# A change to a kernel

A Trainium2 kernel in raw Bass. Each change is traced through the code before it is run; then its result is given, and at the end why.

## The inputs

From the reference program:

~~~python
kernel_name = 'mk_cond_resid_d4_seqx_r4_e3e60c'
~~~

The reference program's inputs, by name, type and shape:

~~~text
x: float32 [8, 256, 1024]
itok_B_0_4: int32 [8]
condB_codebook: float32 [8]
itok_B_0_2: int32 [8]
itok_B_0_7: int32 [8]
L0_cond_weight: float32 [1024, 1024]
L0_cond_lora_A: float32 [5, 1024, 32]
L0_cond_lora_B_w: float32 [1024, 32]
L1_cond_weight: float32 [1024, 1024]
L1_cond_scale_log: float32 [1024, 8, 1]
L1_cond_lora_A: float32 [64, 1024]
L1_cond_lora_B: float32 [1024, 64]
L2_cond_W: float32 [1024, 1024]
L2_cond_lora_A: float32 [5, 1024, 32]
L2_cond_lora_B_w: float32 [1024, 32]
L3_cond_W: float32 [1024, 1024]
L3_cond_Wr: float32 [8, 1024]
L3_cond_A: float32 [8, 16, 1024]
L3_cond_B: float32 [8, 1024, 16]
~~~

## The kernel

This version passes the check below. Parts that the changes do not touch are left out, as marked.

~~~python
from contextlib import ExitStack
from math import factorial
import concourse.bass as bass
from concourse import mybir
ALU = mybir.AluOpType
ACT = mybir.ActivationFunctionType
AX = mybir.AxisListType
F32 = mybir.dt.float32
F32R = mybir.dt.float32r
I32 = mybir.dt.int32
U32 = mybir.dt.uint32
P = 128
LOG2E = 1.4426950408889634
LN2_HIGH = 0.693359375
LN2_LOW = -2.12194440054690583e-4
ROUND = 1.5 * (1 << 23)
EXP_TERMS = 8
EXP_LOW, EXP_HIGH = -87.0, 88.0
BANK = 512
class Chain:
    def __init__(self, eng, sem):
        self.eng, self.sem, self.n = eng, sem, 0
    def __call__(self, instruction):
        instruction.then_inc(self.sem, 1)
        self.n = self.n + 1
        self.eng.wait_ge(self.sem, self.n)
def build(nc, x, lab0, codebook, lab2, lab7, W0, A0, B0, W1, scale_log, A1, B1, W2, A2, B2, W3, Wr, A3, B3, out):
    BATCH, SEQ, D = x.shape
    LABELS, _, R = A0.shape
    R1 = A1.shape[0]
    E, RE, _ = A3.shape
    ER = E * RE
    KT = D // P
    G1 = scale_log.shape[1]
    LEVELS = codebook.shape[0]
    TILES = BATCH * SEQ // P
    PER_BATCH = SEQ // P
    C_H, C_LOGIT, C_LOW2 = D, D + ER, D + ER + E
    C_ALL = C_LOW2 + LABELS * R
    NR = ER + E
    assert (D, PER_BATCH, D // G1, ER, KT, LEVELS, R1, R) == (1024, 2, P, P, 8, 8, 64, 32)
    C_A = D + R
    PASSES = 3 * KT + 2
    B2_PASS, U_PASS = KT - 1, 3 * KT
    HALF = KT // 2
    HD = D // 2
    Q = 32
    QUARTERS = P // Q
    SEL_W, EH, EL, E_PITCH = 2 * R, 2 * R, 2 * R + NR, 2 * R + NR + LABELS * R
    E_W = EL
    STEPS = ("M1", "E1", "E2", "M2", "M4", "M6", "M5", "F11", "M7", "F21", "F22", "M3", "F12")
    LEFT = ("A12", "A11", "A21", "A22", "S3", "S2", "S1", "S4")
    SUMS = ("S1", "S3", "S2", "S4")
    COPIES = ("M1", "M6", "M5", "M7")
    OUTS = ("C11", "C21", "C22", "C12")
    def count(b, names, name, ahead=0):
        return b * len(names) + (ahead * len(names) + names.index(name) + 1)
    RIGHT = (("B11", 0), ("B21", 0), ("T4", 0), ("B11", 1), ("B21", 1), ("T4", 1), ("B11", 2), ("B21", 2), ("T4", 2),
             ("B11", 3), ("T2", 0), ("T1", 0), ("T2", 1), ("T1", 1), ("T2", 2), ("T1", 2), ("B21", 3), ("T4", 3),
             ("T2", 3), ("T1", 3), ("T3", 0), ("T3", 1), ("T3", 2), ("T3", 3), ("B22", 0), ("B22", 1), ("B22", 2),
             ("B22", 3))
    def right_count(op, k):
        return RIGHT.index((op, k)) + 1
    def sum_count(op, k):
        return k + 1 if op == "T1" else HALF + 3 * k + ("T2", "T3", "T4").index(op) + 1
    def thirds(width):
        part = -(-width // 6) * 2 if width < C_ALL else BANK
        return [(n * part, min(width, (n + 1) * part)) for n in range(3)]
    def pass_of(t):
        return t if t < B2_PASS else t + 1 if t < 3 * KT - 1 else t + 2
    def splits(t):
        return t + 1 if t <= 2 * KT else t + 2
    with ExitStack() as ctx:
        def sb(name, shape, dt=F32):
            return ctx.enter_context(nc.sbuf_tensor(name, shape, dt))
        def sem(name):
            return ctx.enter_context(nc.semaphore(name))
# ... lines 78 to 90 left out
        def place(name, at, shape, dt=F32):
            with ExitStack() as spot:
                if at:
                    spot.enter_context(nc.sbuf_tensor(f"{name}_at", [P, at // 4], F32))
                return spot.enter_context(nc.sbuf_tensor(name, shape, dt))
        T_LO = 42240
# ... lines 97 to 121 left out
        def second(w, k):
            return w[:, HALF + k, 0:HD]
        def operand(op, k):
            return {"B11": cm[:, k, 0:HD], "B21": cm[:, HALF + k, 0:HD], "B22": cm[:, HALF + k, HD:D],
                    "T1": t1[:, k], "T2": t2[:, k], "T3": cm[:, k, HD:D], "T4": t4[:, k]}[op]
        def right_lo(op, k):
            return {"B11": cm_lo[:, k, 0:HD], "B21": cm_lo[:, HALF + k, 0:HD], "B22": cm_lo[:, HALF + k, HD:D],
                    "T1": t1_lo[:, k], "T2": t2_lo[:, k], "T3": cm_lo[:, k, HD:D], "T4": t4_lo[:, k]}[op]
        RH_A, RH_B = ("T2", "T1", "T3", "B22"), ("B11", "B21", "T4")
        def right_hi(op, k):
            return rh_b[:, k, RH_B.index(op)] if op in RH_B else rh_a[:, k, RH_A.index(op)]
        xr = [place("xr0", 137984, [P, KT, P]), place("xr1", 146176, [P, KT, P])]
        left_hi = place("left_hi", 171008, [P, 4, HALF, P], F32R)
        left_lo = place("left_lo", 179200, [P, 4, HALF, P], F32R)
        RAW = {"A11": xr[0][:, 0:HALF], "A12": xr[0][:, HALF:KT], "A21": xr[1][:, 0:HALF], "A22": xr[1][:, HALF:KT],
               "S2": xr[0][:, 0:HALF], "S4": xr[0][:, HALF:KT], "S3": xr[1][:, 0:HALF], "S1": xr[1][:, HALF:KT]}
        SLOT = {"A11": 0, "S3": 0, "A12": 1, "S1": 1, "A21": 2, "S2": 2, "A22": 3, "S4": 3}
        parts = [place(f"part{i}", (142080, 144128, 150272, 152320)[i], [P, HD]) for i in range(4)]
        PART_OF = {"M1": 0, "M6": 1, "M5": 2, "M7": 3, "C11": 0, "C12": 1, "C22": 2, "C21": 3}
        a0_raw = place("a0_raw", 154368, [P, KT, LABELS * R])
        sel_raw = place("sel_raw", 159488, [P, KT, 2 * R])
        c_hi, c_lo = place("c_hi", 161536, [P, LABELS * R], F32R), place("c_lo", 162176, [2 * R, LABELS * R], F32R)
        x_st = place("x_st", 195584, [P, D])
        b3_raw = place("b3_raw", 196608, [P, KT, E, RE])
        b3_f, b3_lo = place("b3_f", 199680, [P, D]), place("b3_lo", 199680, [P, D], F32R)
        b3_hi = place("b3_hi", 32768, [P, D], F32R)
        vb_hi, vb_lo = place("vb_hi", 73216, [P, C_LOW2], F32R), place("vb_lo", 77856, [P, C_LOW2], F32R)
        tsel_h, tsel_l = place("tsel_h", 36864, [P, P], F32R), place("tsel_l", 37376, [P, P], F32R)
        vm = [place(f"vm{h}", 37888 + 512 * h, [P, P], F32R) for h in range(2)]
        hgt_h = [place(f"hgt_h{h}", 38912 + 512 * h, [P, P], F32R) for h in range(2)]
        hgt_l = [place(f"hgt_l{h}", 39936 + 512 * h, [P, P], F32R) for h in range(2)]
# ... lines 153 to 155 left out
        top_i = place("top_i", 83392, [P, 8], U32)
        def row(n, rows=slice(0, P), width=D):
            return a_t[rows, n, 0:width]
        a3_st, wr_st, b1_st, b2_st, a1_st = row(6), row(7, slice(0, E)), row(5), row(4, width=KT * R), row(3)
        b1_dup = b1_st.rearrange("p (k u r) -> p k u r", k=KT, u=2)
        b2_raw = b2_st.rearrange("p (k r) -> p k r", k=KT)
        acc = ctx.enter_context(nc.psum_tensor("acc", [P, 2, 3 * BANK], F32))
        aux = ctx.enter_context(nc.psum_tensor("aux", [P, 2 * BANK], F32))
        BANKS = {"X": acc[:, 0, 0:BANK], "E1": acc[:, 0, BANK:BANK + E_W], "Y": acc[:, 0, 2 * BANK:3 * BANK],
                 "W": acc[:, 1, 0:BANK], "Z": acc[:, 1, BANK:2 * BANK], "E2": acc[:, 1, 2 * BANK:2 * BANK + E_W]}
        E_BANK = (BANKS["E1"], BANKS["E2"])
        def aux_at(h, n):
            return aux[:, h * BANK + n * P:h * BANK + (n + 1) * P]
# ... lines 169 to 175 left out
        out_done = [sem(f"out_done{i}") for i in range(4)]
# ... lines 177 to 204 left out
        b3_t, b3_copied, b3_hd, b3_done = sem("b3_t"), sem("b3_copied"), sem("b3_hd"), sem("b3_done")
        bp_part = sem("bp_part")
        bp_added = sem("bp_added")
        vb_hd, vb_done, vb_zero = sem("vb_hd"), sem("vb_done"), sem("vb_zero")
        zeroed, eyed = sem("zeroed"), sem("eyed")
        c_last = sem("c_last")
        t_sum = sem("t_sum")
        r_hd, r_split = sem("r_hd"), sem("r_split")
        e_hd, e_split = sem("e_hd"), sem("e_split")
        sel_ready, tsel_ready = sem("sel_ready"), sem("tsel_ready")
        x_tr = sem("x_tr")
        l_sum, l_hd, l_split = sem("l_sum"), sem("l_hd"), sem("l_split")
        step_done = sem("step_done")
        part_copied = sem("part_copied")
        out_ready = sem("out_ready")
# ... lines 220 to 225 left out
        GLINKS = 10
        WARM, BRIDGE = 14, 16
        E_FIRST, SEL_FIRST = 4, 4
        x_rows = x.rearrange("b s d -> (b s) d")
        out_rows = out.rearrange("b s d -> (b s) d")
        def slices(w):
            return w.rearrange("(k p) i -> p k i", p=P)
        WRITTEN = (tuple(range(KT)), tuple(range(KT)), tuple(reversed(range(KT))))
        def table_count(stage, k):
            return KT * stage + WRITTEN[stage].index(k) + 1
        def read_order(p):
            if p == 2 * KT:
                return tuple(reversed(range(KT)))
            if p == 2 * KT + 1:
                return tuple(reversed(range(KT - 1))) + (KT - 1,)
            return tuple(range(KT))
        def wait_used(eng, p, k):
            at = read_order(p).index(k)
            if at < KT - 1:
                eng.wait_ge(h_used, (KT - 1) * p + at + 1)
            else:
                eng.wait_ge(acc_done, p + 1)
        def a_block(m, ks=slice(0, KT)):
            return a_t[:, ks, 0:D].rearrange("p k (a f) -> p k a f", a=QUARTERS)[:, :, :, bass.ds(m * Q, Q)]
        def quartered(w):
            return w.rearrange("p k (a q) -> p k a q", a=QUARTERS)
        def pair_schedule(eng, pair):
            pair(0, True, True)
            with eng.Fori(1, BATCH - 1) as b:
                pair(b, False, True)
            pair(BATCH - 1, False, False)
        a3_tiles = [(k, min(KT, k + 3)) for k in range(0, KT, 3)]
        def w3_at(k):
            return acc[:, 1, 0:D] if k % 2 else aux[:, :]
        def a3_at(bank, k0, k1):
            return acc[:, min(bank, 1), 2 * BANK:2 * BANK + (k1 - k0) * NR].rearrange("p (k c) -> p k c", k=k1 - k0)
        block = ctx.enter_context(nc.Block())
        @block.sync
        def _(sp):
            def load_w2(t):
                if t >= 2:
                    sp.wait_ge(w_split, splits(t - 2))
                sp.dma_start(w_st[:, t % 2], slices(W2)[:, :, t * P:(t + 1) * P]).then_inc(w_in[t % 2], 16)
            def load_w1(n):
                sp.dma_start(row(n), W1[n * P:(n + 1) * P, :]).then_inc(w1_in[n], 16)
# ... lines 271 to 319 left out
            def load_x(row):
                for a in range(QUARTERS):
                    f0 = a * (D // QUARTERS)
                    sp.dma_start(x_st[a * Q:(a + 1) * Q].rearrange("r (c f) -> r c f", c=QUARTERS),
                                 x_rows[bass.ds(row, P), f0:f0 + D // QUARTERS].rearrange("(c r) f -> r c f", r=Q)
                                 ).then_inc(x_in, 16)
            def store(b, name):
                rows, c0 = b * (2 * P) + (0, P)[name[1] == "2"], (0, HD)[name[2] == "2"]
                sp.wait_ge(out_ready, count(b, OUTS, name))
                sp.dma_start(out_rows[bass.ds(rows, P), c0:c0 + HD],
                             parts[PART_OF[name]][:]).then_inc(out_done[PART_OF[name]], 16)
            sp.wait_ge(b3_t, 1)
            sp.wait_ge(w_split, splits(3 * KT - 1))
            load_x(0)
            sp.wait_ge(x_tr, 2)
            load_x(P)
            sp.wait_ge(x_tr, 4)
            load_x(2 * P)
            def pair_io(b, ahead):
                if ahead > 0:
                    sp.wait_ge(x_tr, b * 4 + 6)
                    load_x(b * (2 * P) + 3 * P)
                store(b, "C11")
                if ahead > 1:
                    sp.wait_ge(x_tr, b * 4 + 8)
                    load_x(b * (2 * P) + 4 * P)
                store(b, "C21")
                store(b, "C22")
                store(b, "C12")
            with sp.Fori(0, BATCH - 2) as b:
                pair_io(b, 2)
            pair_io(BATCH - 2, 1)
            pair_io(BATCH - 1, 0)
            for i in range(4):
                sp.wait_ge(out_done[i], 16 * BATCH)
        @block.gpsimd
        def _(pool):
            def add_eye(tile, m):
                return pool.tensor_tensor(tile[:, m, :], tile[:, m, :], ident[:], ALU.add)
            pool.memset(ident[:], 0.0).then_inc(made, 1)
            pool.wait_ge(made, 1)
# ... lines 361 to 366 left out
            def eye_w2(t):
                pool.wait_ge(w_in[t % 2], 16 * (t // 2 + 1))
                add_eye(w_st[:, t % 2], t).then_inc(w_eye, 1)
            def eye_delta(n):
                pool.wait_ge(v_ready, n + 1)
                at = ldelta[n % 2][:, n * P:(n + 1) * P]
                pool.tensor_tensor(at, at, ident[:], ALU.add).then_inc(ld_eye, 1)
            def eye_w0(k):
                pool.wait_ge(w0_in[k], 32)
                at = w0_raw[:, k, k * P:(k + 1) * P]
                pool.tensor_tensor(at, at, ident[:], ALU.add).then_inc(w0_eye, 1)
            for k in range(KT):
                pool.wait_ge(w3_in[k], 16)
# ... lines 380 to 393 left out
            def label(which, b):
                return pool.value_load(labu[0:1, bass.ds(b + which * BATCH, 1)], min_val=0, max_val=LABELS - 1)
            def select(c, label_, src, c0, ks):
                pool.tensor_copy(sel_raw[:, ks, c:c + R], src[:, ks, bass.ds(label_ * R + c0, R)]).then_inc(sel_ready, 1)
            def select_both(l0, l2, ks=slice(0, KT)):
                select(0, l0, a0_raw, 0, ks)
                select(R, l2, ce, EL, ks)
            def twice(ap, rows):
                return ap.unsqueeze(1).to_broadcast([rows, 2, ap.shape[-1]])
            def mixer(l2):
                for ts, c, rows in ((tsel_h, c_hi, P), (tsel_l, c_lo, 2 * R)):
                    pool.tensor_copy(ts[0:rows].rearrange("p (u c) -> p u c", u=2)[:, :, R:2 * R],
                                     twice(c[0:rows, bass.ds(l2 * R, R)], rows)).then_inc(tsel_ready, 1)
            def left_sum(dst, a, b, op):
                pool.tensor_tensor(RAW[dst], RAW[a], RAW[b], op).then_inc(l_sum, 1)
            def left_sums(b):
                pool.wait_ge(l_split, count(b, LEFT, "A22"))
                pool.sem_inc(room_seen, 1)
                left_sum("S1", "A21", "A22", ALU.add)
                left_sum("S3", "A11", "A21", ALU.subtract)
                pool.wait_ge(l_sum, count(b, SUMS, "S1"))
                pool.sem_inc(room_seen, 1)
                left_sum("S2", "S1", "A11", ALU.subtract)
                pool.wait_ge(l_sum, count(b, SUMS, "S2"))
                pool.sem_inc(room_seen, 1)
                left_sum("S4", "A12", "S2", ALU.subtract)
# ... lines 420 to 448 left out
        def _(act):
            act.sem_inc(acc_free, 2)
            def w_high(t, src, dst=None):
                dst = w_hi[:, t % 2] if dst is None else dst
                act.copy(dst, src).then_inc(w_hi_done, 1)
            def w2_high(t):
                act.wait_ge(w_eye, t + 1)
                w_high(t, w_st[:, t % 2])
# ... lines 457 to 473 left out
            def copy_delta(n):
                act.wait_ge(ld_done, n + 1)
                if n >= 2:
                    act.wait_ge(w1e_done, n - 1)
                act.copy(ldelta[n % 2][:], aux[:, :]).then_inc(ld_ready, 1)
            def normalise(n):
                act.wait_ge(v_ready, n + 1)
                act.wait_ge(tables, 1)
                for gr in range(G1):
                    at = a_t[:, n, gr * P:(gr + 1) * P]
                    act.activation(at, at, ACT.Copy, scale=rscale[:, n, gr:gr + 1]).then_inc(n_ready, 1)
            def evacuate(dst, slot, row0, rows, width):
                parts = thirds(width)
                part = parts[0][1]
                banks = acc[row0:row0 + rows, slot, :].rearrange("p (n c) -> p n c", n=3)
                even = 3 if width == 3 * part else 2
                last = act.copy(dst[:, 0:even * part].rearrange("p (n c) -> p n c", n=even), banks[:, 0:even, 0:part])
                if even == 2:
                    last.then_inc(acc_part, 1)
                    last = act.copy(dst[:, 2 * part:width], banks[:, 2, 0:width - 2 * part])
                last.then_inc(acc_free, 1)
            def w2_step(t):
                act.wait_ge(acc_done, pass_of(t - 2) + 1)
                w2_high(t)
            def w1_high(n):
                act.wait_ge(w1_t, n + 1)
                act.wait_ge(acc_done, pass_of(KT + n - 2) + 1)
                w_high(n, aux[:, :].rearrange("p (k o) -> p k o", k=KT))
            def out_g(m):
                p = pass_of(m)
                act.wait_ge(acc_done, p + 1)
                evacuate(g[:, m, :], p % 2, 0, P, C_LOW2)
            def out_a(n):
                p = pass_of(KT + n)
                act.wait_ge(acc_done, p + 1)
                evacuate(a_t[:, n, :], p % 2, 0, P, C_A)
            def w0_high(k):
                act.wait_ge(w0_eye, k + 1)
                wait_used(act, KT, k)
                act.copy(hg_hi[:, k, 0:C_A], w0_raw[:, k, 0:C_A]).then_inc(split_hi, 1)
# ... lines 514 to 564 left out
            def a_high(t):
                act.wait_ge(acc_done, t)
                w_high(t, a_block(t - 2 * KT), quartered(w_hi[:, t % 2]))
# ... lines 568 to 582 left out
            def out_c(m, slot):
                act.copy(cm[:, m, :], acc[:, slot, 0:D]).then_inc(acc_part, 1)
                act.copy(ce[:, m, EH:], acc[:, slot, 2 * BANK:2 * BANK + E_PITCH - EH]).then_inc(acc_free, 1)
# ... lines 586 to 593 left out
            def left_high(b, name, ahead=0):
                if name[0] == "A":
                    act.wait_ge(x_tr, b * 4 + (ahead * 4 + ("A11", "A12", "A21", "A22").index(name) + 1))
                else:
                    act.wait_ge(l_sum, count(b, SUMS, name))
                act.copy(left_hi[:, SLOT[name]], RAW[name]).then_inc(l_hd, 1)
            def right_high(op, k):
                if op[0] == "T":
                    act.wait_ge(t_sum, sum_count(op, k))
                act.copy(right_hi(op, k), operand(op, k)).then_inc(r_hd, 1)
            def others_high(ks):
                act.copy(e_hi[:, ks, EH:], ce[:, ks, EH:EL]).then_inc(e_hd, 1)
            def sel_high(ks=slice(0, KT)):
                act.copy(e_hi[:, ks, 0:EH], sel_raw[:, ks, :]).then_inc(e_hd, 1)
# ... lines 608 to 651 left out
            def vb_high(half):
                act.copy(vb_hi[half * 2 * R:(half + 1) * 2 * R, :], bp[:, 0:C_LOW2]).then_inc(vb_hd, 1)
            def pair(b, first, ahead):
                def done(name):
                    act.wait_ge(step_done, count(b, STEPS, name))
                def copy_part(name, bank):
                    done(name)
                    if not first:
                        act.wait_ge(out_done[PART_OF[name]], b * 16)
                    act.copy(parts[PART_OF[name]][:], BANKS[bank]).then_inc(part_copied, 1)
                def v_high(h):
                    act.wait_ge(v_tr, b * 2 + (h + 1))
                    act.copy(vt[:], aux_at(h, 0)).then_inc(v_hd, 1)
                def m_high(h):
                    act.wait_ge(mix_done, b * 2 + (h + 1))
                    act.copy(vm[h][:], aux_at(h, 1)).then_inc(m_hd, 1)
                def g_high(h):
                    act.wait_ge(g_tr, b * 2 + (h + 1))
                    act.copy(hgt_h[h][:], aux_at(h, 2)).then_inc(g_hd, 1)
                def exponential(h):
                    act.wait_ge(d_ready, b * 2 + (h + 1))
                    act.activation(gate[:, 24:25], gate[:, 25:26], ACT.Exp).then_inc(e_ready, 1)
# ... lines 674 to 696 left out
                if first:
                    act.copy(b3_hi[:], b3_f[:]).then_inc(b3_hd, 1)
                exponential(1)
                g_high(0)
# ... lines 701 to 704 left out
                    for k in range(HALF):
                        right_high("B22", k)
                if ahead:
                    act.wait_ge(sel_ready, b * 2 + (SEL_FIRST + 2))
                    sel_high()
                copy_part("M5", "Z")
                if ahead:
                    left_high(b, "A12", 1)
                g_high(1)
                copy_part("M7", "X")
                if ahead:
                    left_high(b, "A11", 1)
                    left_high(b, "A21", 1)
                    done("M3")
                    left_high(b, "A22", 1)
            pair_schedule(act, pair)
        @block.vector
        def _(dve):
            link = Chain(dve, dve_chain)
            def w_low(t, src, count, dst=None, high=None):
                dst, high = (w_lo[:, t % 2], w_hi[:, t % 2]) if dst is None else (dst, high)
                dve.wait_ge(w_hi_done, count)
                dve.tensor_tensor(dst, src, high.bitcast(F32), ALU.subtract).then_inc(w_split, 1)
            def w2_low(t):
                w_low(t, w_st[:, t % 2], t + 1)
            for k in range(KT):
# ... lines 731 to 735 left out
                if k in (0, 1):
                    for bank in ((0, 1), (2,))[k]:
                        k0, k1 = a3_tiles[bank]
                        dve.wait_ge(a3_hd, bank + 1)
                        dve.tensor_tensor(hg_lo[:, k0:k1, C_H:C_LOW2], a3_at(bank, k0, k1),
                                          hg_hi[:, k0:k1, C_H:C_LOW2].bitcast(F32), ALU.subtract).then_inc(a3_done, 1)
# ... lines 742 to 757 left out
            def th(j):
                return thr[:, j:j + 1]
# ... lines 760 to 794 left out
            def split_b2():
                dve.wait_ge(b2_hd, 1)
                dve.scalar_tensor_tensor(out=bs[:, :, R:], in0=b2_raw, scalar=0.5, in1=bs[:, :, 0:R].bitcast(F32),
                                         op0=ALU.mult, op1=ALU.subtract).then_inc(b2_done, 1)
# ... lines 799 to 812 left out
            def add_delta(x):
                dve.wait_ge(w1_in[x], 16)
                dve.wait_ge(ld_ready, x + 1)
                dve.tensor_tensor(row(x), row(x), ldelta[x % 2][:], ALU.add).then_inc(v_ready, 1)
            def add_bp(rows, slot, psum_rows, width):
                for bank, (c0, c1) in enumerate(thirds(width)):
                    last = dve.tensor_tensor(bp[rows, c0:c1], acc[psum_rows, slot, bank * BANK:bank * BANK + c1 - c0],
                                             bp[rows, c0:c1], ALU.add)
                    if bank < 2:
                        last.then_inc(bp_part, 1)
                last.then_inc(bp_added, 1)
            def w1_low(n):
                w_low(n, aux[:, :].rearrange("p (k o) -> p k o", k=KT), KT + n + 1)
            def w0_low(k):
                dve.wait_ge(split_hi, KT + k + 1)
                dve.tensor_tensor(hg_lo[:, k, 0:C_A], w0_raw[:, k, 0:C_A], hg_hi[:, k, 0:C_A].bitcast(F32),
                                  ALU.subtract).then_inc(h_ready, 1)
# ... lines 830 to 885 left out
            w1_low(7)
            def a_low(ks, count):
                w_low(0, a_block(0, ks), count, quartered(w_lo[:, 0, ks]), quartered(w_hi[:, 0, ks]))
            a_low(slice(0, KT - 1), 2 * KT + 1)
# ... lines 890 to 902 left out
            with dve.Fori(0, KT // 2 - 1) as i:
                for h in range(2):
                    m = i * 2 + h
                    w_low(h, a_block(m + 2), m + (2 * KT + 4), quartered(w_lo[:, h]), quartered(w_hi[:, h]))
            def add_or_take(dst, a, b, op, sem_):
                dve.tensor_tensor(dst, a, b, op).then_inc(sem_, 1)
            def right_sums(k):
                dve.wait_ge(t_sum, sum_count("T1", k))
                add_or_take(t2[:, k], operand("B22", k), t1[:, k], ALU.subtract, t_sum)
                add_or_take(operand("T3", k), operand("B22", k), operand("T3", k), ALU.subtract, t_sum)
                dve.wait_ge(t_sum, sum_count("T2", k))
                add_or_take(t4[:, k], operand("B21", k), t2[:, k], ALU.subtract, t_sum)
            def right_low(op, k):
                dve.wait_ge(r_hd, right_count(op, k))
                dve.tensor_tensor(right_lo(op, k), operand(op, k), right_hi(op, k).bitcast(F32),
                                  ALU.subtract).then_inc(r_split, 1)
            def others_low(ks, n):
                dve.wait_ge(e_hd, n)
                dve.tensor_tensor(e_lo[:, ks, EH:EL], ce[:, ks, EH:EL], e_hi[:, ks, EH:].bitcast(F32),
                                  ALU.subtract).then_inc(e_split, 1)
            def sel_low(n, ks=slice(0, KT)):
                dve.wait_ge(e_hd, n)
                dve.tensor_tensor(e_lo[:, ks, 0:EH], sel_raw[:, ks, :], e_hi[:, ks, 0:EH].bitcast(F32),
                                  ALU.subtract).then_inc(e_split, 1)
            def x_turn(b, h, ahead=0):
                dve.wait_ge(x_in, b * (32 * QUARTERS) + 16 * QUARTERS * (2 * ahead + h + 1))
                for half in range(2):
                    ks = slice(half * HALF, (half + 1) * HALF)
                    dve.transpose(xr[h].rearrange("p k (c r) -> p c k r", r=Q)[:, :, ks].bitcast(U32),
                                  x_st[:].rearrange("p (c k q) -> p c k q", c=QUARTERS, q=Q)[:, :, ks].bitcast(U32)
                                  ).then_inc(x_tr, 1)
            def left_low(b, name, ahead=0):
                dve.wait_ge(l_hd, count(b, LEFT, name, ahead))
                dve.tensor_tensor(left_lo[:, SLOT[name]], RAW[name], left_hi[:, SLOT[name]].bitcast(F32),
                                  ALU.subtract).then_inc(l_split, 1)
            def left_sums(b):
                dve.wait_ge(x_tr, b * 4 + 4)
                add_or_take(RAW["S1"], RAW["A21"], RAW["A22"], ALU.add, l_sum)
                add_or_take(RAW["S3"], RAW["A11"], RAW["A21"], ALU.subtract, l_sum)
                dve.wait_ge(l_sum, count(b, SUMS, "S1"))
                add_or_take(RAW["S2"], RAW["S1"], RAW["A11"], ALU.subtract, l_sum)
                dve.wait_ge(l_sum, count(b, SUMS, "S2"))
                add_or_take(RAW["S4"], RAW["A12"], RAW["S2"], ALU.subtract, l_sum)
            for k in range(HALF):
                dve.wait_ge(acc_free, 2 + 2 * KT + 2 + k)
                add_or_take(t1[:, k], cm[:, k, HD:D], cm[:, k, 0:HD], ALU.subtract, t_sum)
            for k in range(2):
                dve.wait_ge(acc_free, 2 + 2 * KT + 2 + HALF + k)
                right_sums(k)
            for lead in (R, 3 * R):
                rows = slice(lead, lead + R)
                dve.tensor_copy(c_hi[rows, :].rearrange("p (l c) -> p l c", l=LABELS),
                                ident[rows, rows].unsqueeze(1).to_broadcast([R, LABELS, R])).then_inc(vb_done, 1)
            dve.memset(c_lo[R:2 * R].bitcast(F32), 0.0).then_inc(vb_done, 1)
            dve.wait_ge(acc_done, 3 * KT)
            x_turn(0, 0)
            left_low(0, "A12")
            left_low(0, "A11")
            dve.wait_ge(acc_free, 2 + 3 * KT)
            right_sums(2)
            x_turn(0, 1)
            left_low(0, "A21")
            left_low(0, "A22")
            left_sums(0)
            dve.wait_ge(acc_free, 2 + U_PASS + 1)
            add_bp(slice(0, R), 0, slice(0, R), C_ALL)
            for k in range(3):
# ... lines 970 to 988 left out
            def pair(b, first, ahead):
                def done(name):
                    dve.wait_ge(step_done, count(b, STEPS, name))
                def v_copy(h):
                    done(("E1", "E2")[h])
                    dve.tensor_copy(v_sb[:], E_BANK[h][:, 0:EH].unsqueeze(1).to_broadcast([P, 2, 2 * R])).then_inc(v_out, 1)
                def v_low(h):
                    dve.wait_ge(v_hd, b * 2 + (h + 1))
                    dve.tensor_tensor(vt[2 * R:], aux_at(h, 0)[2 * R:], vt[2 * R:].bitcast(F32),
                                      ALU.subtract).then_inc(v_split, 1)
                def m_low(h):
                    dve.wait_ge(m_hd, b * 2 + (h + 1))
                    dve.tensor_tensor(vm[h][2 * R:], aux_at(h, 1)[2 * R:], vm[h][2 * R:].bitcast(F32),
                                      ALU.subtract).then_inc(m_split, 1)
                def g_low(h):
                    dve.wait_ge(g_hd, b * 2 + (h + 1))
                    dve.tensor_tensor(hgt_l[h][:], aux_at(h, 2), hgt_h[h][:].bitcast(F32),
                                      ALU.subtract).then_inc(g_split, 1)
                lg, top, idx, g0, g1 = (gate[:, 8 * n:8 * n + 8] for n in (0, 1, 2, 4, 5))
                def best_two(h):
                    link.n = b * (2 * GLINKS) + (base + h * GLINKS)
                    dve.wait_ge(r_done, b * 2 + (h + 1))
                    link(dve.tensor_tensor(lg, E_BANK[h][:, EH + ER:EL], bias7[:, b, :], ALU.add))
                    dve.sem_inc(logits_seen, 1)
                    link(dve.max(top, lg))
                    dve.tensor_tensor(gate[:, 25:26], gate[:, 9:10], gate[:, 8:9], ALU.subtract).then_inc(d_ready, 1)
                    link(dve.max_index(top_i[:], top, lg))
                    link(dve.tensor_copy(idx[:, 0:2], top_i[:, 0:2]))
                def gated(h):
                    dve.wait_ge(e_ready, b * 2 + (h + 1))
                    link(dve.tensor_scalar(gate[:, 26:27], gate[:, 24:25], 1.0, 0.5, ALU.add, ALU.mult))
                    link(dve.reciprocal(gate[:, 27:28], gate[:, 26:27]))
                    link(dve.tensor_scalar(gate[:, 28:29], gate[:, 27:28], gate[:, 24:25], None, ALU.mult))
                    link(dve.tensor_scalar(g0, iota_f[:], idx[:, 0:1], gate[:, 27:28], ALU.is_equal, ALU.mult))
                    link(dve.tensor_scalar(g1, iota_f[:], idx[:, 1:2], gate[:, 28:29], ALU.is_equal, ALU.mult))
                    link(dve.tensor_tensor(g0, g0, g1, ALU.add))
                    if h == 1:
                        dve.wait_ge(g_tr, b * 2 + 1)
                    dve.tensor_tensor(hg[:], E_BANK[h][:, EH:EH + ER].rearrange("p (e r) -> p e r", e=E),
                                      g0.unsqueeze(2).to_broadcast([P, E, RE]), ALU.mult).then_inc(hg_ready, 1)
                def out(name, bank, step, copied):
                    done(step)
                    dve.wait_ge(part_copied, count(b, COPIES, copied))
                    part = parts[PART_OF[name]][:]
                    dve.tensor_tensor(part, BANKS[bank], part, ALU.add).then_inc(out_ready, 1)
                v_copy(0)
                left_low(b, "S3")
                if first:
                    right_low("T4", 3)
                v_low(0)
                if first:
# ... lines 1040 to 1049 left out
                m_low(1)
                gated(0)
                if first:
                    right_low("T1", 3)
                left_low(b, "S1")
                best_two(1)
                left_low(b, "S4")
                gated(1)
                if first:
                    dve.wait_ge(b3_hd, 1)
                    dve.tensor_tensor(b3_lo[:], b3_f[:], b3_hi[:].bitcast(F32), ALU.subtract).then_inc(b3_done, 1)
                g_low(0)
                if first:
                    for k in range(HALF):
                        right_low("T3", k)
                if ahead:
                    x_turn(b, 0, 1)
                    sel_low(b + (E_FIRST + 1))
                out("C11", "Y", "F11", "M1")
                if ahead:
                    left_low(b, "A12", 1)
                g_low(1)
                if first:
                    for k in range(HALF):
                        right_low("B22", k)
                if ahead:
                    x_turn(b, 1, 1)
                    left_low(b, "A11", 1)
                out("C21", "W", "F21", "M7")
                if ahead:
                    left_low(b, "A21", 1)
                out("C22", "X", "F22", "M5")
                if ahead:
                    left_low(b, "A22", 1)
                out("C12", "Z", "F12", "M6")
            base = link.n
            pair_schedule(dve, pair)
        @block.tensor
        def _(pe):
            def turn_tile(dst, src):
                return pe.transpose(dst, src, ident[0:src.shape[0], 0:src.shape[0]])
            TABLES = ((hg_hi, hg_lo), (hg_hi, hg_lo), (hc_hi, hc_lo))
            WIDTHS = (C_LOW2, C_A, C_ALL)
            def tile_of(stage, k, at, slot, pairs, banks=(0, 1, 2)):
                pe.wait_ge(h_ready, table_count(stage, k))
                if stage == 2:
                    pe.wait_ge(a2_done, WRITTEN[2].index(k) + 1)
                for n, (a, b) in enumerate(pairs):
                    for bank in banks:
                        c0, c1 = thirds(WIDTHS[stage])[bank]
                        last = pe.matmul(acc[0:a.shape[-1], slot, bank * BANK:bank * BANK + c1 - c0],
                                         a[:, k, :], b[:, k, c0:c1], start=(at == 0 and n == 0),
                                         stop=(at == KT - 1 and n == len(pairs) - 1), skip_group_check=True)
                if 2 in banks:
                    last.then_inc(h_used if at < KT - 1 else acc_done, 1)
            def three_pairs(stage, h):
                hi, lo = TABLES[stage]
                return (w_hi[:, h], hi), (w_hi[:, h], lo), (w_lo[:, h], hi)
            def small_pass(stage, p):
                hi, lo = TABLES[stage]
                for at, k in enumerate(read_order(p)):
                    tile_of(stage, k, at, p % 2, ((bs, hi), (bs[:, :, 0:R], lo)))
            def turn_w3(k):
                pe.wait_ge(w3_eye, k + 1)
                if k >= 2:
                    pe.wait_ge(h_ready, k - 1)
                for n in range(KT):
                    last = turn_tile(w3_at(k)[:, n * P:(n + 1) * P], g[:, n, k * P:(k + 1) * P])
                last.then_inc(w3_t, 1)
# ... lines 1119 to 1122 left out
            def turn_a3(tiles):
                for c0, c1, st in ((0, ER, a3_st), (ER, NR, wr_st)):
                    for bank in tiles:
                        k0, k1 = a3_tiles[bank]
                        for k in range(k0, k1):
                            last = turn_tile(a3_at(bank, k0, k1)[:, k - k0, c0:c1], st[:, k * P:(k + 1) * P])
                last.then_inc(a3_t, 1)
# ... lines 1130 to 1167 left out
            def turn_w1(n):
                pe.wait_ge(w1e_done, n + 1)
                if n in (0, 2, 4):
                    pe.wait_ge(ld_ready, 6 + n // 2)
                else:
                    pe.wait_ge(w_split, splits(KT + n - 1))
                for k in range(KT):
                    last = turn_tile(aux[:, k * P:(k + 1) * P], a_t[:, n, k * P:(k + 1) * P])
                last.then_inc(w1_t, 1)
            DELTA_FIRST = {3: 2, 4: 3, 5: 4, 7: 5}
            DELTA_AT = {(1, 1): 0, (1, 6): 1, (10, 0): 6, (12, 0): 7}
            TURN_W1_AT = {p: (5 if p in (KT + 2, KT + 4) else 3) for p in range(KT, 2 * KT)}
            def one_pass(stage, p, t):
                pe.wait_ge(w_split, splits(t))
                pe.wait_ge(acc_free, p + 1)
                for at, k in enumerate(read_order(p)):
                    if (p, at) in DELTA_AT:
                        delta(DELTA_AT[p, at])
                    if TURN_W1_AT.get(p) == at:
                        turn_w1(p - KT)
                    if at == KT - 1 and p == 2 * KT + 1:
                        pe.wait_ge(w_split, splits(t) + 1)
                    tile_of(stage, k, at, p % 2, three_pairs(stage, t % 2))
# ... lines 1191 to 1217 left out
            one_pass(2, 3 * KT + 1, 3 * KT - 1)
            def three(dst, a, b, start=False, stop=False):
                (ah, al), (bh, bl) = a, b
                for n, (p, q) in enumerate(((ah, bh), (ah, bl), (al, bh))):
                    last = pe.matmul(dst, p, q, start=start and n == 0, stop=stop and n == 2, skip_group_check=True)
                return last
            def pair(b, first, ahead):
                def product(bank, name, op, ks, start=False):
                    slot = SLOT[name]
                    for k in ks:
                        if first:
                            pe.wait_ge(r_split, right_count(op, k))
                        last = three(BANKS[bank], (left_hi[:, slot, k, :], left_lo[:, slot, k, :]),
                                     (right_hi(op, k), right_lo(op, k)), start=start and k == 0)
                    return last
                def others(h, ks):
                    for k in ks:
                        if first:
                            pe.wait_ge(e_split, 2 if k < KT - 1 else E_FIRST)
                        slot = SLOT[(("A11", "A12"), ("A21", "A22"))[h][k // HALF]]
                        last = three(E_BANK[h], (left_hi[:, slot, k % HALF, :], left_lo[:, slot, k % HALF, :]),
                                     (e_hi[:, k, :], e_lo[:, k, 0:E_W]), start=k == 0)
                    return last
                def finish(bank, h, half):
                    cols = slice(half * HD, (half + 1) * HD)
                    pe.matmul(BANKS[bank], vm[h][:], vb_hi[:, cols], start=False, stop=False, skip_group_check=True)
                    pe.matmul(BANKS[bank], vm[h][:], vb_lo[:, cols], start=False, stop=False, skip_group_check=True)
                    three(BANKS[bank], (hgt_h[h][:], hgt_l[h][:]), (b3_hi[:, cols], b3_lo[:, cols]),
                          stop=True).then_inc(step_done, 1)
                def turn_v(h):
                    pe.wait_ge(v_out, b * 2 + (h + 1))
                    turn_tile(aux_at(h, 0), v_sb[:].rearrange("p u c -> p (u c)")).then_inc(v_tr, 1)
                def mix(h):
                    pe.wait_ge(v_split, b * 2 + (h + 1))
                    pe.wait_ge(tsel_ready, b * 2 + 2)
                    pe.matmul(aux_at(h, 1), tsel_h[:], vt[:], start=True, stop=False, skip_group_check=True)
                    pe.matmul(aux_at(h, 1), tsel_l[:], vt[:], start=False, stop=True,
                              skip_group_check=True).then_inc(mix_done, 1)
                def correct_others(h):
                    pe.wait_ge(m_split, b * 2 + (h + 1))
                    if first:
                        pe.wait_ge(vb_hd, 4)
                        pe.wait_ge(vb_done, 5)
                        pe.wait_ge(vb_zero, 1)
                    at = E_BANK[h][:, EH:EL]
                    pe.matmul(at, vm[h][:], vb_hi[:, D:C_LOW2], start=False, stop=False, skip_group_check=True)
                    pe.matmul(at, vm[h][:], vb_lo[:, D:C_LOW2], start=False, stop=True,
                              skip_group_check=True).then_inc(r_done, 1)
                def turn_g(h):
                    pe.wait_ge(hg_ready, b * 2 + (h + 1))
                    turn_tile(aux_at(h, 2), hg[:].rearrange("p e r -> p (e r)")).then_inc(g_tr, 1)
                def wait_left(name):
                    pe.wait_ge(l_split, count(b, LEFT, name))
                def wait_out(name):
                    if not first:
                        pe.wait_ge(out_ready, b * len(OUTS) + (OUTS.index(name) + 1 - len(OUTS)))
# ... lines 1274 to 1304 left out
                mix(1)
                product("W", "A22", "T4", range(1, HALF)).then_inc(step_done, 1)
                correct_others(1)
                wait_left("S2")
                pe.wait_ge(part_copied, count(b, COPIES, "M1"))
                product("X", "S2", "T2", range(3))
                turn_g(0)
                product("X", "S2", "T2", range(3, HALF)).then_inc(step_done, 1)
                wait_left("S1")
                wait_out("C12")
                product("Z", "S1", "T1", range(HALF), start=True).then_inc(step_done, 1)
                pe.wait_ge(g_split, b * 2 + 1)
                if first:
                    pe.wait_ge(b3_done, 1)
                finish("Y", 0, 0)
                pe.wait_ge(part_copied, count(b, COPIES, "M6"))
                product("X", "S3", "T3", range(1))
                turn_g(1)
                product("X", "S3", "T3", range(1, HALF)).then_inc(step_done, 1)
                pe.wait_ge(g_split, b * 2 + 2)
                finish("W", 1, 0)
                pe.wait_ge(part_copied, count(b, COPIES, "M7"))
                finish("X", 1, 1)
                wait_left("S4")
                pe.wait_ge(part_copied, count(b, COPIES, "M5"))
                product("Z", "S4", "B22", range(HALF)).then_inc(step_done, 1)
                finish("Z", 0, 1)
            pair_schedule(pe, pair)
    return nc
_INS = ['x', 'itok_B_0_4', 'condB_codebook', 'itok_B_0_2', 'itok_B_0_7', 'L0_cond_weight', 'L0_cond_lora_A',
        'L0_cond_lora_B_w', 'L1_cond_weight', 'L1_cond_scale_log', 'L1_cond_lora_A', 'L1_cond_lora_B',
        'L2_cond_W', 'L2_cond_lora_A', 'L2_cond_lora_B_w', 'L3_cond_W', 'L3_cond_Wr', 'L3_cond_A', 'L3_cond_B']
def kernel(**inputs):
# ... lines 1338 to 1343 left out
    for name in _INS:
        a = _np.ascontiguousarray(inputs[name])
        arrays[f"in_{name}_dram"] = a
        args.append(nc.dram_tensor(f"in_{name}_dram", a.shape, _mybir.dt.from_np(a.dtype), kind="ExternalInput").ap())
    shape = inputs['x'].shape
    args.append(nc.dram_tensor("out_0_dram", shape, _mybir.dt.float32, kind="ExternalOutput").ap())
# ... lines 1350 to 1353 left out
~~~

## The check

Each version is built for the chip and then run in the instruction-level simulator with its race detector on. The run must end, and the outputs must be finite and agree with the reference within bounds. A version can fail by a data race, a semaphore race, a deadlock, NaN or inf, wrong values, a read of memory that it has not written, or a refusal by the build. The simulator fills memory that was never written with NaN and refuses most reads of bytes that still belong to an earlier tile.

## Change 1, to the kernel above

~~~diff
--- before.py
+++ after.py
@@ -62,7 +62,7 @@
     def right_count(op, k):
         return RIGHT.index((op, k)) + 1
     def sum_count(op, k):
-        return k + 1 if op == "T1" else HALF + 3 * k + ("T2", "T3", "T4").index(op) + 1
+        return k + 1 if op == "T1" else HALF + 3 * k + ("T2", "T4", "T3").index(op) + 1
     def thirds(width):
         part = -(-width // 6) * 2 if width < C_ALL else BANK
         return [(n * part, min(width, (n + 1) * part)) for n in range(3)]
@@ -137,6 +137,7 @@
                "S2": xr[0][:, 0:HALF], "S4": xr[0][:, HALF:KT], "S3": xr[1][:, 0:HALF], "S1": xr[1][:, HALF:KT]}
         SLOT = {"A11": 0, "S3": 0, "A12": 1, "S1": 1, "A21": 2, "S2": 2, "A22": 3, "S4": 3}
         parts = [place(f"part{i}", (142080, 144128, 150272, 152320)[i], [P, HD]) for i in range(4)]
+        HALVES = (slice(0, HD // 2), slice(HD // 2, HD))
         PART_OF = {"M1": 0, "M6": 1, "M5": 2, "M7": 3, "C11": 0, "C12": 1, "C22": 2, "C21": 3}
         a0_raw = place("a0_raw", 154368, [P, KT, LABELS * R])
         sel_raw = place("sel_raw", 159488, [P, KT, 2 * R])
@@ -323,11 +324,11 @@
                     sp.dma_start(x_st[a * Q:(a + 1) * Q].rearrange("r (c f) -> r c f", c=QUARTERS),
                                  x_rows[bass.ds(row, P), f0:f0 + D // QUARTERS].rearrange("(c r) f -> r c f", r=Q)
                                  ).then_inc(x_in, 16)
-            def store(b, name):
+            def store(b, name, c=slice(0, HD), after=0):
                 rows, c0 = b * (2 * P) + (0, P)[name[1] == "2"], (0, HD)[name[2] == "2"]
-                sp.wait_ge(out_ready, count(b, OUTS, name))
-                sp.dma_start(out_rows[bass.ds(rows, P), c0:c0 + HD],
-                             parts[PART_OF[name]][:]).then_inc(out_done[PART_OF[name]], 16)
+                sp.wait_ge(out_ready, count(b, OUTS, name) + after)
+                sp.dma_start(out_rows[bass.ds(rows, P), c0 + c.start:c0 + c.stop],
+                             parts[PART_OF[name]][:, c]).then_inc(out_done[PART_OF[name]], 16)
             sp.wait_ge(b3_t, 1)
             sp.wait_ge(w_split, splits(3 * KT - 1))
             load_x(0)
@@ -345,13 +346,17 @@
                     load_x(b * (2 * P) + 4 * P)
                 store(b, "C21")
                 store(b, "C22")
-                store(b, "C12")
+                if ahead > 0:
+                    store(b, "C12")
+                else:
+                    for n, c in enumerate(HALVES):
+                        store(b, "C12", c, n)
             with sp.Fori(0, BATCH - 2) as b:
                 pair_io(b, 2)
             pair_io(BATCH - 2, 1)
             pair_io(BATCH - 1, 0)
             for i in range(4):
-                sp.wait_ge(out_done[i], 16 * BATCH)
+                sp.wait_ge(out_done[i], 16 * (BATCH + (i == PART_OF["C12"])))
         @block.gpsimd
         def _(pool):
             def add_eye(tile, m):
@@ -708,9 +713,12 @@
                     act.wait_ge(sel_ready, b * 2 + (SEL_FIRST + 2))
                     sel_high()
                 copy_part("M5", "Z")
+                if first:
+                    g_high(1)
                 if ahead:
                     left_high(b, "A12", 1)
-                g_high(1)
+                if not first:
+                    g_high(1)
                 copy_part("M7", "X")
                 if ahead:
                     left_high(b, "A11", 1)
@@ -909,9 +917,10 @@
             def right_sums(k):
                 dve.wait_ge(t_sum, sum_count("T1", k))
                 add_or_take(t2[:, k], operand("B22", k), t1[:, k], ALU.subtract, t_sum)
-                add_or_take(operand("T3", k), operand("B22", k), operand("T3", k), ALU.subtract, t_sum)
                 dve.wait_ge(t_sum, sum_count("T2", k))
                 add_or_take(t4[:, k], operand("B21", k), t2[:, k], ALU.subtract, t_sum)
+            def third_sum(k):
+                add_or_take(operand("T3", k), operand("B22", k), operand("T3", k), ALU.subtract, t_sum)
             def right_low(op, k):
                 dve.wait_ge(r_hd, right_count(op, k))
                 dve.tensor_tensor(right_lo(op, k), operand(op, k), right_hi(op, k).bitcast(F32),
@@ -949,6 +958,7 @@
             for k in range(2):
                 dve.wait_ge(acc_free, 2 + 2 * KT + 2 + HALF + k)
                 right_sums(k)
+                third_sum(k)
             for lead in (R, 3 * R):
                 rows = slice(lead, lead + R)
                 dve.tensor_copy(c_hi[rows, :].rearrange("p (l c) -> p l c", l=LABELS),
@@ -960,6 +970,7 @@
             left_low(0, "A11")
             dve.wait_ge(acc_free, 2 + 3 * KT)
             right_sums(2)
+            third_sum(2)
             x_turn(0, 1)
             left_low(0, "A21")
             left_low(0, "A22")
@@ -1026,11 +1037,11 @@
                         dve.wait_ge(g_tr, b * 2 + 1)
                     dve.tensor_tensor(hg[:], E_BANK[h][:, EH:EH + ER].rearrange("p (e r) -> p e r", e=E),
                                       g0.unsqueeze(2).to_broadcast([P, E, RE]), ALU.mult).then_inc(hg_ready, 1)
-                def out(name, bank, step, copied):
+                def out(name, bank, step, copied, c=slice(0, HD)):
                     done(step)
                     dve.wait_ge(part_copied, count(b, COPIES, copied))
-                    part = parts[PART_OF[name]][:]
-                    dve.tensor_tensor(part, BANKS[bank], part, ALU.add).then_inc(out_ready, 1)
+                    part = parts[PART_OF[name]][:, c]
+                    dve.tensor_tensor(part, BANKS[bank][:, c], part, ALU.add).then_inc(out_ready, 1)
                 v_copy(0)
                 left_low(b, "S3")
                 if first:
@@ -1053,22 +1064,27 @@
                     right_low("T1", 3)
                 left_low(b, "S1")
                 best_two(1)
-                left_low(b, "S4")
+                if not first:
+                    left_low(b, "S4")
                 gated(1)
+                g_low(0)
                 if first:
                     dve.wait_ge(b3_hd, 1)
                     dve.tensor_tensor(b3_lo[:], b3_f[:], b3_hi[:].bitcast(F32), ALU.subtract).then_inc(b3_done, 1)
-                g_low(0)
-                if first:
+                    third_sum(3)
                     for k in range(HALF):
                         right_low("T3", k)
+                    g_low(1)
+                    left_low(b, "S4")
+                    dve.wait_ge(l_split, count(b, LEFT, "S4"))
                 if ahead:
                     x_turn(b, 0, 1)
                     sel_low(b + (E_FIRST + 1))
                 out("C11", "Y", "F11", "M1")
                 if ahead:
                     left_low(b, "A12", 1)
-                g_low(1)
+                if not first:
+                    g_low(1)
                 if first:
                     for k in range(HALF):
                         right_low("B22", k)
@@ -1081,7 +1097,11 @@
                 out("C22", "X", "F22", "M5")
                 if ahead:
                     left_low(b, "A22", 1)
-                out("C12", "Z", "F12", "M6")
+                if ahead:
+                    out("C12", "Z", "F12", "M6")
+                else:
+                    out("C12", "Z", "M3", "M6", HALVES[0])
+                    out("C12", "Z", "F12", "M6", HALVES[1])
             base = link.n
             pair_schedule(dve, pair)
         @block.tensor
@@ -1222,13 +1242,13 @@
                     last = pe.matmul(dst, p, q, start=start and n == 0, stop=stop and n == 2, skip_group_check=True)
                 return last
             def pair(b, first, ahead):
-                def product(bank, name, op, ks, start=False):
+                def product(bank, name, op, ks, start=False, c=slice(0, HD)):
                     slot = SLOT[name]
                     for k in ks:
                         if first:
                             pe.wait_ge(r_split, right_count(op, k))
-                        last = three(BANKS[bank], (left_hi[:, slot, k, :], left_lo[:, slot, k, :]),
-                                     (right_hi(op, k), right_lo(op, k)), start=start and k == 0)
+                        last = three(BANKS[bank][:, c], (left_hi[:, slot, k, :], left_lo[:, slot, k, :]),
+                                     (right_hi(op, k)[:, c], right_lo(op, k)[:, c]), start=start and k == 0)
                     return last
                 def others(h, ks):
                     for k in ks:
@@ -1238,11 +1258,11 @@
                         last = three(E_BANK[h], (left_hi[:, slot, k % HALF, :], left_lo[:, slot, k % HALF, :]),
                                      (e_hi[:, k, :], e_lo[:, k, 0:E_W]), start=k == 0)
                     return last
-                def finish(bank, h, half):
-                    cols = slice(half * HD, (half + 1) * HD)
-                    pe.matmul(BANKS[bank], vm[h][:], vb_hi[:, cols], start=False, stop=False, skip_group_check=True)
-                    pe.matmul(BANKS[bank], vm[h][:], vb_lo[:, cols], start=False, stop=False, skip_group_check=True)
-                    three(BANKS[bank], (hgt_h[h][:], hgt_l[h][:]), (b3_hi[:, cols], b3_lo[:, cols]),
+                def finish(bank, h, half, c=slice(0, HD)):
+                    cols, at = slice(half * HD + c.start, half * HD + c.stop), BANKS[bank][:, c]
+                    pe.matmul(at, vm[h][:], vb_hi[:, cols], start=False, stop=False, skip_group_check=True)
+                    pe.matmul(at, vm[h][:], vb_lo[:, cols], start=False, stop=False, skip_group_check=True)
+                    three(at, (hgt_h[h][:], hgt_l[h][:]), (b3_hi[:, cols], b3_lo[:, cols]),
                           stop=True).then_inc(step_done, 1)
                 def turn_v(h):
                     pe.wait_ge(v_out, b * 2 + (h + 1))
@@ -1327,8 +1347,13 @@
                 finish("X", 1, 1)
                 wait_left("S4")
                 pe.wait_ge(part_copied, count(b, COPIES, "M5"))
-                product("Z", "S4", "B22", range(HALF)).then_inc(step_done, 1)
-                finish("Z", 0, 1)
+                if ahead:
+                    product("Z", "S4", "B22", range(HALF)).then_inc(step_done, 1)
+                    finish("Z", 0, 1)
+                else:
+                    for c in HALVES:
+                        product("Z", "S4", "B22", range(HALF), c=c)
+                        finish("Z", 0, 1, c)
             pair_schedule(pe, pair)
     return nc
 _INS = ['x', 'itok_B_0_4', 'condB_codebook', 'itok_B_0_2', 'itok_B_0_7', 'L0_cond_weight', 'L0_cond_lora_A',
~~~

### Trace

1. Hunks in order.
 - `sum_count`: the order of T2, T3, T4 within a `k` becomes T2, T4, T3 (semaphore `t_sum`).
 - `HALVES`: two column slices, 0:256 and 256:512.
 - `store`: column slice and `after` (`out_ready`, `out_done`, `parts`); the last pair stores C12 in two pieces, and the final wait for `out_done[1]` grows by 16.
 - ACT: in the first pair `g_high(1)` moves before `left_high(b, "A12", 1)`.
 - DVE: T3 is split off as `third_sum`, called after `right_sums` for k = 0, 1, 2; k = 3 moves into the first pair.
 - DVE `out`: column slice of `parts` and the bank.
 - DVE first pair: `left_low` S4, `g_low(0)`, `g_low(1)` move; a wait on `l_split` is added.
 - DVE last pair: C12 in two halves, waiting for "M3" and "F12".
 - PE: `product` and `finish` take columns; in the last pair Z is computed as two column halves (PSUM bank Z, `step_done`).

2. `t_sum` counts. T1 gives 1 to 4. For k = 0: T2 is 4+0+1 = 5, T4 6, T3 7, matching `right_sums(0)` then `third_sum(0)`. For k = 1: 8, 9, 10; k = 2: 11, 12, 13. For k = 3: T2 14, T4 15, and `third_sum(3)` 16. The call of `right_sums(3)` lies in left-out lines, but its function no longer emits T3, so T4 is 15 if T3 of k = 3 comes last, as printed. `right_high("T4", 3)` needs 15 and cannot depend on the late T3. The counts agree.

3. Does the late T3 deadlock? ACT's `right_high("T3", 3)` waits for 16, while DVE reaches `third_sum(3)` only after `dve.wait_ge(b3_hd, 1)`. ACT must therefore copy `b3_hi` before its T3 splits. That call is not printed. `right_high("B22", k)` stands inside an `if first:` after the left-out lines 701 to 704, and `RIGHT` puts T3 directly before B22, so a place after `g_high(0)` is consistent. If the T3 calls stood earlier, this would hang; the printed lines do not show that. This remains a small risk.

4. Is the T3 operand still intact? `operand("T3", 3)` is `cm[:, 3, HD:D]`, read for T1 long before. B22 for k = 3 is `cm[:, 7, HD:D]`, which `right_low("B22", k)` reads still later, so it must survive anyway. The following `right_low("T3", 3)` waits for `r_hd`, behind ACT's wait for 16. The read after write is ordered by that line.

5. First pair, DVE now takes `g_low(1)` before `x_turn(b, 0, 1)`. It needs ACT's `g_high(1)`, which needs `turn_g(1)` on PE. PE reaches that after `finish("Y", 0, 0)` (needs `g_split` 1 and `b3_done`, both earlier on DVE) and `product("X", "S3", "T3", range(1))` (needs T3 k = 0 split, earlier on DVE, and M6 copied). On ACT, `copy_part("M5", "Z")` waits for step M5, which PE issues before `finish` of Y. ACT takes `g_high(1)` before `left_high(b, "A12", 1)`, whose `x_tr` comes from the later `x_turn`. The old ACT order would have locked here; the moved line avoids the cycle. In the other pairs both engines keep the old order.

6. S4 in the first pair. Its `left_low` reads `xr[0][:, HALF:KT]`, then `x_turn` overwrites xr[0]. The new `dve.wait_ge(l_split, count(b, LEFT, "S4"))` asks for 8 and orders them; the ACT read is covered by the `l_hd` wait inside `left_low`. The `l_split` order S3, S2, S1, S4, A12 still follows `LEFT`. PE asks for S4 only after `finish("X", 1, 1)`, which does not need S4. No cycle.

7. Stores. In the last pair `out_ready` rises five times: C11, C21, C22, C12 first half at 4·BATCH, second half at 4·BATCH+1. `store(b, "C12", c, n)` waits for exactly these. `out_done[1]` ends at 16·(BATCH+1), the full total of both DMAs in flight, so no intermediate count is trusted. ACT's wait for `b * 16` precedes these stores. The DMA of columns 0:256 and the DVE write of 256:512 are disjoint in SBUF.

8. `step_done` in the last pair. The M3 increment on `product` is dropped, and two `finish` calls each increment once: counts 12 and 13 of the pair, read by DVE as "M3" and "F12". ACT's `done("M3")` is under `if ahead:`. The total remains 13. Accumulation flags: `start` stays False on both halves, so the partial sum of `product("Z", "S1", "T1", range(HALF), start=True)` is added to, and no clear touches the other half. Right operand widths of 256 columns match the destination slices. The values would be right.

9. What runs beside the DVE read of the first half? Z is `acc[:, 1, BANK:2 * BANK]`, 512 fp32 values, one whole 2 KiB bank. PE runs
 `for c in HALVES:` / `product("Z", "S4", "B22", range(HALF), c=c)` / `finish("Z", 0, 1, c)`.
 For columns 0:256 this is 12 matmuls plus 5, the last incrementing `step_done` to count 12. PE then goes straight on to 12 + 5 matmuls on columns 256:512 of the same bank. The second trip has no wait: in the last pair `first` is False, so even the `r_split` wait is absent. Count 12 releases DVE for `out("C12", "Z", "M3", "M6", HALVES[0])`, which reads `BANKS["Z"][:, 0:256]` on all 128 partitions.

10. Can anything separate the two? Suppose DVE is late, still on `out("C22", "X", "F22", "M5")`. That needs F22, which precedes all Z work of the two halves on PE, so DVE has the time of 17 matmuls to finish 512 columns and will normally be waiting at count 12. Its read then starts as PE begins the second half. No semaphore from DVE back to PE exists between the halves. The bytes are disjoint, but the Trainium skill's PSUM page says a TensorE write and a VectorE read on one bank and quadrant at once raise `PSUM_COLLISION`, whether the bytes are the same or disjoint columns, and that guarding must be by bank.

11. Does the earlier code share a bank like this? Copies of Z and X are fenced by `part_copied` before PE writes again; `aux_at` columns of one bank are handed over through `v_split`, `m_split` and `g_split`. In the old last pair, `out("C12", "Z", "F12", "M6")` waited for the whole bank. Among the printed pair lines, this is the new unfenced sharing.

12. Weighing. The reordering in the first pair and the counters hold on printed lines; the position of ACT's T3 splits is unseen. The certain finding is the last pair: PE writes half of bank Z while DVE reads the other half, with nothing ordering them. The forecast is a PSUM bank conflict, unless the detector judges only overlapping bytes.

Verdict before the run: it fails with a data race (chance of passing: 27 in 100).

### Result

The version failed with a data race.

~~~text
PsumBankConflict: PSUM bank conflict (core 0): DVE READ(acc) and the earlier PE WRITE(acc) both use PSUM bank 4, partitions 0-31, and nothing orders them: the earlier instruction is PE instruction #3375 and engine DVE is only synchronized with PE instructions through #3358.
Prior Instruction I-4977 :  PE Matmult out=[dt.float32@acc_set+2304:[[3072, 128], [1, 256]]] in=[dt.float32r@b3_hi_set+768:[[1024, 128], [1, 256]], dt.float32r@hgt_l0_set:[[128, 128], [1, 128]]] start_tensor_calc=False stop_tensor_calc=True tile_size=(128, 128) tile_position=(0, 0)  update:S[step_done]++1
Current Instruction I-2202 : DVE TensorTensor wait:S[part_copied]>=30 out=[dt.float32@part1_set:[[512, 128], [1, 256]]] in=[dt.float32@acc_set+2048:[[3072, 128], [1, 256]], dt.float32@part1_set:[[512, 128], [1, 256]]] op=AluOpType.add  update:S[out_ready]++1
~~~

## Trying a fix

Steps 9 and 10 found it: DVE reads `acc` at 2048 (Z, bank 4), ordered through PE #3358, the first `finish`; #3375 ends the second at 2304. PE needs a wait on DVE's first read; this keeps the early "M3" half, which waiting for "F12" would lose.

~~~diff
--- before.py
+++ after.py
@@ -1353,4 +1353,6 @@
                 else:
                     for c in HALVES:
+                        if c.start:
+                            pe.wait_ge(out_ready, count(b, OUTS, "C12"))
                         product("Z", "S4", "B22", range(HALF), c=c)
                         finish("Z", 0, 1, c)
~~~

PE's second half now waits for `out_ready` at 4·BATCH, raised by DVE's first C12 half, which needs only count 12 of the pair's steps, so no cycle arises. The second half's increment comes after that wait through "F12". The accumulation bits in Z stay as they were. The remaining risk is a second fault near the end of the last pair, such as the two stores on `out_done[1]`, whose final wait asks for their full total. Chance of passing: 92 in 100.

The patched version passed the check.

The run confirms that ordering PE's second half after DVE's read removes the conflict; the patched version was not run on a chip. The patch cures the fault, keeps both halves and early `store`, and gives up PE's second half overlapping that read. "needs only count 12 of the pair's steps" is too narrow: DVE also waits for M6 through `part_copied` and passes C11, C21 and C22 first.

## Why change 1 failed

The deciding rule is on the Trainium skill's PSUM page: accesses by two engines to one bank and quadrant must be ordered, even on disjoint columns. Before the change, `out("C12", "Z", "F12", "M6")` waited for the end of all work on Z. A chip would be harmed where the two accesses overlap, and nothing prevents that: `PSUM_COLLISION` with wrong data in the read (not run).

The trace in hindsight. Steps 9 and 10 decided it, with their count of 17 matmuls per half and no semaphore from DVE back to PE between the halves.

Step 3 rested on unseen ACT lines, and step 2 on an unseen call of `right_sums(3)`. The failure arises in the last pair: `part_copied` 30 = 4·7 + 2, so b = 7. The first pair therefore did not hang, and the patched version, which keeps those hunks, ran to its end. Step 12's reservation about overlapping bytes is settled too: the checker judges by bank and partitions, not by bytes. The estimate in step 10 that DVE "will normally be waiting" is a guess about timing. Step 8's claim of right values agrees with the patched version, which accumulates both halves in Z in the same way and passed.

To carry over. When a PSUM result is split by columns so that its first part can be read early, check whether the parts share a 2 KiB bank. Disjoint columns do not let TensorE go on writing while VectorE reads, so each part needs its own bank or a wait.
